# A change to a kernel

A Trainium2 kernel in raw Bass. Each change is traced through the code before it is run; then its result is given, and at the end why.

## The inputs

The reference program's inputs, by name, type and shape:

~~~text
r_dense_features: float32 [512, 128]
ids: int32 [512, 26]
tbl_0: float32 [1000, 128]
tbl_1: float32 [12500, 128]
tbl_2: float32 [1250, 128]
tbl_3: float32 [1000, 128]
tbl_4: float32 [1000, 128]
tbl_5: float32 [1000, 128]
tbl_6: float32 [125000, 128]
tbl_7: float32 [1000, 128]
tbl_8: float32 [1250, 128]
tbl_9: float32 [12500, 128]
tbl_10: float32 [1250, 128]
tbl_11: float32 [1000, 128]
tbl_12: float32 [12500, 128]
tbl_13: float32 [12500, 128]
tbl_14: float32 [12500, 128]
tbl_15: float32 [1000, 128]
tbl_16: float32 [12500, 128]
tbl_17: float32 [1000, 128]
tbl_18: float32 [1000, 128]
tbl_19: float32 [1000, 128]
tbl_20: float32 [12500, 128]
tbl_21: float32 [1000, 128]
tbl_22: float32 [1250, 128]
tbl_23: float32 [1250, 128]
tbl_24: float32 [1250, 128]
tbl_25: float32 [1250, 128]
W_top1: float32 [607, 512]
b_top1: float32 [512]
W_top2: float32 [512, 256]
b_top2: float32 [256]
W_top3: float32 [256, 1]
~~~

## The kernel

This version passes the check below.

~~~python
import itertools
from contextlib import ExitStack
import concourse.bass as bass
from concourse import mybir
BATCH = 512
FEATURES = 26
DIM = 128
TILE = 128
TILES = BATCH // TILE
HIDDEN1 = 512
HIDDEN2 = 256
SLOT_PITCH = 32
ONEHOT_TABLES = [0, 3, 4, 5, 7, 11, 15, 17, 18, 19, 21]
ONEHOT_ROWS = 1000
ROW_CHUNKS = 8
ROW_PARTS = ONEHOT_ROWS // ROW_CHUNKS
ROW_PIECES = [(0, 112), (112, ROW_PARTS)]
TABLE_BUFFERS = 3
ID_ROWS = 32
IDS_AHEAD = 2
SLOTS = FEATURES + 1
GATHERED_TABLES = [f for f in range(FEATURES) if f not in ONEHOT_TABLES]
N_ONEHOT = len(ONEHOT_TABLES)
N_GATHERED = len(GATHERED_TABLES)
DENSE_SLOT = N_ONEHOT
FIRST_GATHERED_SLOT = N_ONEHOT + 1
SLOT_FEATURE = ONEHOT_TABLES + [FEATURES] + GATHERED_TABLES
PAIR_CHUNKS = 4
BIAS_ROW = SLOTS
FULL_COPIES = [(0, 0, 4, 1), (1, 0, 23, 1), (2, 0, 8, 1), (3, 0, 0, 1)]
PAIR_COPIES = [(q, c, a, step, PAIR_CHUNKS, SLOTS if q == 0 else SLOT_PITCH) for q, c, a, step in FULL_COPIES]
PAIR_COPIES += [(1, 0, 8, 1, 4, 12), (2, 0, 19, 3, 1, 23), (0, 0, 16, 1, 3, 18), (2, 1, 20, 1, 3, 22)]
PAIR_COPIES += [(3, 0, 12, 1, 4, 16), (2, 0, 3, 1, 4, 8), (0, 0, 0, 2, 2, 3)]
def dlrm_tower(nc, gather_ids, onehot_ids, spread, tables, dense_t, w_pairs, w_dense, small, w2, identity,
               out):
    F32, I32 = mybir.dt.float32, mybir.dt.int32
    F16, F32R = mybir.dt.float16, mybir.dt.float32r
    ALU, ACT = mybir.AluOpType, mybir.ActivationFunctionType
    BATCH_T = 4
    BATCHES = -(-N_GATHERED // BATCH_T)
    BATCH_SIZE = [min(BATCH_T, N_GATHERED - BATCH_T * b) for b in range(BATCHES)]
    QUARTER = TILE // 4
    GATHERS_AHEAD, GATHERS_PER_TABLE = 4, 3
    LATER_GATHERS = GATHERS_AHEAD + GATHERS_PER_TABLE * (N_ONEHOT + 1)
    HELD_BY_DOTS = {40: 1, 46: 2, 52: 3}
    WARMING = 29
    WARMING_BETWEEN = 6
    CHUNKS1 = HIDDEN1 // 128
    CHUNKS2 = HIDDEN2 // 128
    ctx = ExitStack()
    with ctx:
        def sb(name, shape, dt=F32):
            return ctx.enter_context(nc.sbuf_tensor(name, shape, dt))
        def pb(name, shape):
            return ctx.enter_context(nc.psum_tensor(name, shape, F32))
        def sem(name):
            return ctx.enter_context(nc.semaphore(name))
        gather_idx = sb("gather_idx", [128, TILES, N_GATHERED], I32)
        rows = sb("rows", [128, 2, N_GATHERED, DIM])
        embT = sb("embT", [128, BATCH, SLOT_PITCH])
        pairs = sb("pairs", [128, 2, PAIR_CHUNKS, TILE])
        ident = sb("ident", [128, 128])
        ids_i = sb("ids_i", [ID_ROWS, BATCH], I32)
        ids_f = sb("ids_f", [128, BATCH], F16)
        spread_f = sb("spread_f", [128, N_ONEHOT * ROW_PARTS], F16)
        ids_h = sb("ids_h", [ROW_PARTS, N_ONEHOT, BATCH], F16)
        warmed = sb("warmed", [128, 128], F16)
        zeros = sb("zeros", [128, 128], F16)
        table = sb("table", [ROW_PARTS, TABLE_BUFFERS, ROW_CHUNKS, DIM])
        high = sb("high", [ROW_PARTS, 2, ROW_CHUNKS, DIM], F32R)
        low = sb("low", [ROW_PARTS, 2, ROW_CHUNKS, DIM], F32R)
        onehot = sb("onehot", [ROW_PARTS, 2, ROW_CHUNKS, BATCH], F32R)
        denseT = sb("denseT", [128, BATCH])
        wp = sb("wp", [128, PAIR_CHUNKS, HIDDEN1])
        wd = sb("wd", [128, 2, HIDDEN1])
        w2s = sb("w2s", [128, CHUNKS1, HIDDEN2])
        smalls = sb("smalls", [128, 2 * CHUNKS2])
        b2s, w3s = smalls[:, 0:CHUNKS2], smalls[:, CHUNKS2:2 * CHUNKS2]
        h1 = sb("h1", [128, 2, CHUNKS1, TILE])
        h2 = sb("h2", [128, 2, CHUNKS2, TILE])
        y = sb("y", [1, BATCH])
        turned = pb("turned", [128, BATCH_T, TILE])
        dots = pb("dots", [128, QUARTER, 2 * SLOT_PITCH])
        hidden = [pb(f"hidden{i}", [128, CHUNKS1, TILE]) for i in range(2)]
        last_layers = pb("last_layers", [128, 512])
        HALF_BATCH = BATCH // 2
        banks = [dots[:, 8 * i:8 * (i + 1), :].rearrange("p a b -> p (a b)") for i in range(4)]
        selected, relative = banks[0:2], banks[2:4]
        late = {N_ONEHOT - 2: last_layers[:, 0:HALF_BATCH],
                N_ONEHOT - 1: hidden[1][:, 0:2, :].rearrange("p a b -> p (a b)")}
        def hidden_block(t, m):
            if t == TILES - 1 and m >= CHUNKS1 // 2:
                return turned[:, m, :]
            return hidden[t % 2][:, m, :]
        gather_ids_loaded = sem("gather_ids_loaded")
        ident_loaded = sem("ident_loaded")
        spread_loaded = sem("spread_loaded")
        onehot_ids_loaded = sem("onehot_ids_loaded")
        first_loaded = [sem(f"first_loaded{i}") for i in range(2)]
        table_loaded = [sem(f"table_loaded{i}") for i in range(TABLE_BUFFERS)]
        mlp_loaded = sem("mlp_loaded")
        dense_loaded = sem("dense_loaded")
        gathered = [[sem(f"gathered{i}_{b}") for b in range(BATCHES)] for i in range(2)]
        zeros_ready = sem("zeros_ready")
        ids_padded = sem("ids_padded")
        spread_padded = sem("spread_padded")
        ids_converted = sem("ids_converted")
        ids_spread = sem("ids_spread")
        ids_relative = sem("ids_relative")
        high_ready = sem("high_ready")
        low_ready = sem("low_ready")
        onehot_ready = sem("onehot_ready")
        table_selected = sem("table_selected")
        table_placed = sem("table_placed")
        dense_placed = sem("dense_placed")
        weights_added = sem("weights_added")
        transposed = sem("transposed")
        batch_placed = [sem("batch_placed_act"), sem("batch_placed_dve")]
        pairs_filled = sem("pairs_filled")
        pads_zeroed = sem("pads_zeroed")
        dots_done = sem("dots_done")
        pairs_copied = [sem("pairs_copied_act"), sem("pairs_copied_dve")]
        layer1_done = sem("layer1_done")
        h1_ready = sem("h1_ready")
        layer2_done = sem("layer2_done")
        h2_ready = [sem("h2_ready_act"), sem("h2_ready_dve")]
        layer3_done = sem("layer3_done")
        y_ready = sem("y_ready")
        stored = sem("stored")
        HALF = ROW_CHUNKS // 2
        def parts(i):
            return [(0, HALF), (HALF, ROW_CHUNKS)] if i == 0 else [(0, ROW_CHUNKS)]
        def highs_to(i, chunk):
            return sum(len(parts(n)) for n in range(i)) + sum(first <= chunk for first, _ in parts(i))
        def lows_to(i, chunk):
            return 2 * i + 1 + chunk // HALF
        def loads_of(i):
            return i // TABLE_BUFFERS + (i % TABLE_BUFFERS > 0)
        NAMES = {"T": "table", "D": "dots", "C": "copies", "B": "batch", "P": "dense", "L": "layer1", "R": "relu1",
                 "M": "layer2", "Y": "layer3", "W": "warming"}
        STEPS = [(NAMES[w[0]], *map(int, w[1:].split("."))) for w in """
            T0 T1 B0.0 T2 B0.1 T3 B0.2 T4 B0.3 T5 B1.0 T6 T7 B1.1 T8 B1.2 T9.0 B1.3 T9.1 T9.2
            T10.0 B2.0 T9.3 T9.4 D0 C0.0 T10.1 T10.2 T10.3 T10.4 C0.1 P0 B2.1 P1 W14 B2.2
            D1 C1.0 B2.3 L0.0 L0.1 R0 C1.1 B3.0 M0 Y0
            D2 C2.0 L1.0 L1.1 R1 C2.1 B3.1 P2 M1 B3.2 Y1 B3.3
            D3 C3.0 L2.0 L2.1 R2 C3.1 P3 M2
            L3.0 Y2 L3.1 R3 M3 Y3""".split()]
        PLACERS = [0, 0, 0, 0, 0, 0, 0, 0, 1, 0, 1, 0, 1, 0, 1, 1]
        APART = 2 * BATCHES + 2
        def batch_no(t, b):
            return t * BATCHES + b
        def batch_placer(n):
            return PLACERS[n]
        def placed_by(engine, n):
            return sum(batch_placer(b) == engine for b in range(n))
        MLP_LOADS = [(smalls[:, :], small), (wd[:, :, :], w_dense), (w2s[:, :, :], w2)]
        MLP_LOADS += [(wp[:, c:last, :], w_pairs[:, c:last, :]) for c, last in ((0, 2), (2, PAIR_CHUNKS))]
        MLP_LOADED = 16 * len(MLP_LOADS)
        block = ctx.enter_context(nc.Block())
        @block.sync
        def _(sp):
            def load_rows(i, first, last, done):
                rows_of_part = tables[ONEHOT_TABLES[i]][:, :].rearrange("(p c) d -> p c d", c=ROW_CHUNKS)
                for a, b in ROW_PIECES:
                    sp.dma_start(table[a:b, i % TABLE_BUFFERS, first:last, :], rows_of_part[a:b, first:last, :]
                                 ).then_inc(done, 16)
            def load_table(i):
                if i >= TABLE_BUFFERS:
                    sp.wait_ge(low_ready, lows_to(i - TABLE_BUFFERS, ROW_CHUNKS - 1))
                load_rows(i, 0, ROW_CHUNKS, table_loaded[i % TABLE_BUFFERS])
            def load_weights(n):
                dst, src = MLP_LOADS[n]
                sp.dma_start(dst, src).then_inc(mlp_loaded, 16)
            sp.dma_start(spread_f[0:ID_ROWS, :], spread).then_inc(spread_loaded, 16)
            for n, (first, last) in enumerate(parts(0)):
                load_rows(0, first, last, first_loaded[n])
            load_table(1)
            load_table(2)
            sp.dma_start(ident[:, :], identity).then_inc(ident_loaded, 16)
            load_table(3)
            load_table(4)
            sp.dma_start(denseT[:, :], dense_t).then_inc(dense_loaded, 16)
            load_table(5)
            for n in range(len(MLP_LOADS)):
                load_table(6 + n)
                load_weights(n)
            sp.wait_ge(y_ready, TILES)
            sp.dma_start(out, y[0:1, :]).then_inc(stored, 16)
            sp.wait_ge(stored, 16)
        @block.gpsimd
        def _(pool):
            for start, end in ((ID_ROWS, 64), (64, 128)):
                nc.gpsimd.memset(spread_f[start:end, :], 0.0).then_inc(spread_padded, 1)
            pool.wait_ge(gather_ids_loaded, 16)
            for t in range(TILES):
                for n in range(N_GATHERED):
                    b = n // BATCH_T
                    k = t * N_GATHERED + n
                    if GATHERS_AHEAD + GATHERS_PER_TABLE <= k < LATER_GATHERS:
                        pool.wait_ge(table_selected, (k - GATHERS_AHEAD) // GATHERS_PER_TABLE)
                    if k in HELD_BY_DOTS:
                        pool.wait_ge(dots_done, HELD_BY_DOTS[k])
                    if t >= 2 and n % BATCH_T == 0:
                        pool.wait_ge(transposed, batch_no(t - 2, b) + 1)
                    pool.indirect_dma_start(
                        out=rows[:, t % 2, n, :], out_offset=None, in_=tables[GATHERED_TABLES[n]][:, :],
                        in_offset=bass.IndirectOffsetOnAxis(ap=gather_idx[:, t, n:n + 1], axis=0),
                    ).then_inc(gathered[t % 2][b], 16)
        def transposes_of(n):
            return last_layers[:, :].rearrange("p (a b) -> p a b", a=BATCH_T) if n == APART else turned
        def place_batch(eng, copy, engine, t, b):
            eng.wait_ge(transposed, batch_no(t, b) + 1)
            n, s = BATCH_SIZE[b], FIRST_GATHERED_SLOT + BATCH_T * b
            copy(embT[:, t * TILE:(t + 1) * TILE, s:s + n].rearrange("p b s -> p s b"),
                 transposes_of(batch_no(t, b))[:, 0:n, :]).then_inc(batch_placed[engine], 1)
        COPIES = [[(j, copy) for j in quarters for copy in PAIR_COPIES[0:4]] +
                  [(j, copy) for copy in PAIR_COPIES[4:] for j in quarters] for quarters in ((0, 1), (2, 3))]
        ALL = 2 * len(PAIR_COPIES)
        def copy_dots(eng, copy, engine, t, i):
            if i == 0:
                eng.wait_ge(dots_done, t + 1)
                if t == 0:
                    eng.wait_ge(pairs_filled, 1)
                if t >= 2:
                    eng.wait_ge(layer1_done, 2 * (t - 1))
            for n in range(ALL * i // 2, ALL * (i + 1) // 2):
                j, (q, c, column, step, columns, height) = COPIES[engine][n]
                first = SLOTS * (j % 2) + column
                source = dots[32 * j:32 * j + height, :, first:first + step * (columns - 1) + 1:step]
                under = [k for k in range(n) if COPIES[engine][k][0] == j and COPIES[engine][k][1][0] == q]
                if under:
                    eng.wait_ge(pairs_copied[engine], ALL * t + under[-1] + 1)
                copy(pairs[32 * q:32 * q + height, t % 2, c:c + columns, QUARTER * j:QUARTER * (j + 1)],
                     source.rearrange("p g c -> p c g")).then_inc(pairs_copied[engine], 1)
        @block.scalar
        def _(act):
            def copy(dst, src):
                return nc.scalar.copy(dst, src)
            def relate_ids(i):
                act.wait_ge(ids_spread, i + 1)
                nc.scalar.copy(ids_h[:, i, :], relative[i % 2][0:ROW_PARTS, :]).then_inc(ids_relative, 1)
            def split_high(i):
                for n, (first, last) in enumerate(parts(i)):
                    if i == 0:
                        act.wait_ge(first_loaded[n], 16 * len(ROW_PIECES))
                    else:
                        act.wait_ge(table_loaded[i % TABLE_BUFFERS], 16 * len(ROW_PIECES) * loads_of(i))
                    if i >= 2:
                        act.wait_ge(table_selected, i - 1)
                    nc.scalar.copy(high[:, i % 2, first:last, :], table[:, i % TABLE_BUFFERS, first:last, :]
                                   ).then_inc(high_ready, 1)
            def step(kind, t, i=0):
                if kind == "table" and i == 0:
                    if t + IDS_AHEAD < N_ONEHOT:
                        relate_ids(t + IDS_AHEAD)
                    if t + 2 < N_ONEHOT:
                        split_high(t + 2)
                    act.wait_ge(table_selected, t + 1)
                    samples = slice(0, HALF_BATCH if t in late else BATCH)
                    nc.scalar.copy(embT[:, samples, t], selected[t % 2][:, samples]).then_inc(table_placed, 1)
                elif kind == "table" and i == 4:
                    act.wait_ge(table_selected, t + 1 + len(late))
                    nc.scalar.copy(embT[:, HALF_BATCH:BATCH, t], late[t]).then_inc(table_placed, 1)
                elif kind == "batch" and batch_placer(batch_no(t, i)) == 0:
                    place_batch(act, copy, 0, t, i)
                elif kind == "copies":
                    copy_dots(act, copy, 0, t, i)
                elif kind == "relu1":
                    for n in range(2):
                        act.wait_ge(layer1_done, 2 * (t + 1) if t < TILES - 1 else 2 * t + 1 + n)
                        blocks = slice(CHUNKS1 // 2 * n, CHUNKS1 // 2 * (n + 1))
                        bank = turned if t == TILES - 1 and n == 1 else hidden[t % 2]
                        nc.scalar.activation(h1[:, t % 2, blocks, :], bank[:, blocks, :], ACT.Relu
                                             ).then_inc(h1_ready, 1)
                elif kind == "layer2":
                    act.wait_ge(layer2_done, CHUNKS2 * t + 1)
                    nc.scalar.activation(h2[:, t % 2, 0, :], last_layers[:, 0:TILE], ACT.Relu,
                                         bias=b2s[:, 0:1]).then_inc(h2_ready[0], 1)
            act.dma_start(ids_i[:, :], onehot_ids).then_inc(onehot_ids_loaded, 16)
            act.dma_start(gather_idx[:, :, :], gather_ids).then_inc(gather_ids_loaded, 16)
            act.wait_ge(zeros_ready, 1)
            nc.scalar.activation(warmed[:, :], zeros[:, :], ACT.Identity)
            act.wait_ge(onehot_ids_loaded, 16)
            nc.scalar.copy(ids_f[0:ID_ROWS, :], ids_i[:, :]).then_inc(ids_converted, 1)
            relate_ids(0)
            split_high(0)
            relate_ids(1)
            split_high(1)
            for s in STEPS:
                step(*s)
        @block.vector
        def _(dve):
            def copy(dst, src):
                return nc.vector.tensor_copy(dst, src)
            def make_onehot(i, first, last):
                if i >= 2:
                    dve.wait_ge(table_selected, i - 1)
                dve.wait_ge(ids_relative, i + 1)
                for c in range(first, last):
                    nc.vector.tensor_scalar(onehot[:, i % 2, c, :], ids_h[:, i, :], float(c),
                                            None, ALU.is_equal).then_inc(onehot_ready, 1)
            def split_low(i, n):
                first, last = HALF * n, HALF * (n + 1)
                dve.wait_ge(high_ready, highs_to(i, first))
                if i >= 2:
                    dve.wait_ge(table_selected, i - 1)
                nc.vector.tensor_tensor(low[:, i % 2, first:last, :], table[:, i % TABLE_BUFFERS, first:last, :],
                                        high[:, i % 2, first:last, :].bitcast(F32), ALU.subtract
                                        ).then_inc(low_ready, 1)
            def step(kind, t, i=0):
                if kind == "table" and i == 0:
                    if t + 1 < N_ONEHOT:
                        make_onehot(t + 1, 0, 2)
                        split_low(t + 1, 0)
                        make_onehot(t + 1, 2, HALF + 1)
                        split_low(t + 1, 1)
                        make_onehot(t + 1, HALF + 1, ROW_CHUNKS)
                    if t == 2:
                        dve.wait_ge(dense_loaded, 16)
                        nc.vector.tensor_copy(embT[:, :, DENSE_SLOT].rearrange("p (a g u) -> p a u g", u=2, g=QUARTER),
                                              denseT[:, :].rearrange("p (a u g) -> p a u g", u=2, g=QUARTER)
                                              ).then_inc(dense_placed, 1)
                    if t + 1 == N_ONEHOT:
                        dve.wait_ge(mlp_loaded, MLP_LOADED)
                        nc.vector.tensor_tensor(wd[:, 0, :], wd[:, 0, :], wd[:, 1, :], ALU.add
                                                ).then_inc(weights_added, 1)
                        nc.vector.memset(pairs[0:32, :, :, :], 1.0).then_inc(pairs_filled, 1)
                elif kind == "batch" and batch_placer(batch_no(t, i)) == 1:
                    place_batch(dve, copy, 1, t, i)
                elif kind == "copies":
                    copy_dots(dve, copy, 1, t, i)
                elif kind == "layer2":
                    dve.wait_ge(layer2_done, CHUNKS2 * (t + 1))
                    nc.vector.tensor_scalar(h2[:, t % 2, 1, :], hidden[t % 2][:, 0, :], b2s[:, 1:2], 0.0,
                                            ALU.add, ALU.max).then_inc(h2_ready[1], 1)
                elif kind == "layer3":
                    dve.wait_ge(layer3_done, t + 1)
                    nc.vector.tensor_copy(y[0:1, t * TILE:(t + 1) * TILE], last_layers[0:1, TILE:2 * TILE]
                                          ).then_inc(y_ready, 1)
            nc.vector.memset(zeros[:, :], 0.0).then_inc(zeros_ready, 1)
            for first, last in ((ID_ROWS, 64), (64, 128)):
                nc.vector.memset(ids_f[first:last, :], 0.0).then_inc(ids_padded, 1)
            nc.vector.memset(embT[:, :, SLOTS:SLOT_PITCH], 0.0).then_inc(pads_zeroed, 1)
            for n in range(2):
                make_onehot(0, HALF * n, HALF * (n + 1))
                split_low(0, n)
            for s in STEPS:
                step(*s)
        @block.tensor
        def _(pe):
            def cols(m):
                return slice(128 * m, 128 * (m + 1))
            def spread_ids(i):
                if i == 0:
                    pe.wait_ge(ids_padded, 2)
                    pe.wait_ge(spread_padded, 2)
                    pe.wait_ge(spread_loaded, 16)
                    pe.wait_ge(ids_converted, 1)
                if i >= 2:
                    pe.wait_ge(ids_relative, i - 1)
                nc.tensor.matmul(relative[i % 2][0:ROW_PARTS, :], spread_f[:, ROW_PARTS * i:ROW_PARTS * (i + 1)],
                                 ids_f[:, :], start=True, stop=True
                                 ).then_inc(ids_spread, 1)
            def warm(count):
                for _ in range(count):
                    nc.tensor.matmul(last_layers[:, 0:128], zeros[:, :], zeros[:, :], start=True, stop=True)
            def step(kind, t, i=0):
                if kind == "warming":
                    pe.wait_ge(table_placed, N_ONEHOT + 1)
                    warm(t)
                elif kind == "table" and i == 0:
                    if t + IDS_AHEAD < N_ONEHOT:
                        spread_ids(t + IDS_AHEAD)
                    if t >= 2:
                        pe.wait_ge(table_placed, t - 1)
                    samples = slice(0, HALF_BATCH if t in late else BATCH)
                    for first, after in ((0, HALF), (HALF, ROW_CHUNKS)):
                        order = [(part, c) for c in range(first, after) for part in (high, low)]
                        if t == 0:
                            order = [(part, c) for part in (high, low) for c in range(first, after)]
                        for part, c in order:
                            if c == first and part is high:
                                pe.wait_ge(high_ready, highs_to(t, c))
                            if c == first and part is low:
                                pe.wait_ge(low_ready, lows_to(t, c))
                            if part is high:
                                pe.wait_ge(onehot_ready, t * ROW_CHUNKS + c + 1)
                            last = nc.tensor.matmul(selected[t % 2][:, samples], part[:, t % 2, c, :],
                                                    onehot[:, t % 2, c, samples],
                                                    start=(part is high and c == 0),
                                                    stop=(part is low and c == ROW_CHUNKS - 1))
                    last.then_inc(table_selected, 1)
                elif kind == "table":
                    for c in (2 * i - 2, 2 * i - 1):
                        for part in (high, low):
                            last = nc.tensor.matmul(late[t], part[:, t % 2, c, :],
                                                    onehot[:, t % 2, c, HALF_BATCH:BATCH],
                                                    start=(part is high and c == 0),
                                                    stop=(part is low and c == ROW_CHUNKS - 1))
                    if i == 4:
                        last.then_inc(table_selected, 1)
                elif kind == "batch":
                    n = batch_no(t, i)
                    if n == 0:
                        pe.wait_ge(ident_loaded, 16)
                    pe.wait_ge(gathered[t % 2][i], 16 * BATCH_SIZE[i] * (t // 2 + 1))
                    if n == APART:
                        pe.wait_ge(table_placed, N_ONEHOT + 1)
                    elif n >= 1:
                        previous = n - 2 if n == APART + 1 else n - 1
                        placer = batch_placer(previous)
                        pe.wait_ge(batch_placed[placer], placed_by(placer, previous + 1))
                    for m in range(BATCH_SIZE[i]):
                        last = nc.tensor.transpose(transposes_of(n)[:, m, :], rows[:, t % 2, BATCH_T * i + m, :],
                                                   ident[:, :])
                    last.then_inc(transposed, 1)
                elif kind == "dots":
                    for engine in range(2):
                        pe.wait_ge(batch_placed[engine], placed_by(engine, batch_no(t + 1, 0)))
                    if t == 0:
                        pe.wait_ge(pads_zeroed, 1)
                        pe.wait_ge(dense_placed, 1)
                        pe.wait_ge(ids_relative, N_ONEHOT)
                        pe.wait_ge(table_placed, N_ONEHOT)
                    if t == HALF_BATCH // TILE:
                        pe.wait_ge(table_placed, N_ONEHOT + len(late))
                    if t >= 1:
                        for engine in range(2):
                            pe.wait_ge(pairs_copied[engine], ALL * t)
                    for g in range(QUARTER):
                        for h in range(2):
                            s = t * TILE + 2 * (QUARTER * h + g)
                            last = nc.tensor.matmul(dots[64 * h:64 * (h + 1), g, 0:2 * SLOTS],
                                                    embT[:, s:s + 2, :].rearrange("p u s -> p (u s)"),
                                                    embT[:, s:s + 2, 0:SLOTS], start=True, stop=True)
                    last.then_inc(dots_done, 1)
                elif kind == "dense":
                    if t == 0:
                        pe.wait_ge(mlp_loaded, MLP_LOADED)
                        pe.wait_ge(weights_added, 1)
                    if t == 1:
                        pe.wait_ge(table_placed, N_ONEHOT + len(late))
                    if t >= 2:
                        pe.wait_ge(h2_ready[1], t - 1)
                    if t == TILES - 1:
                        for engine in range(2):
                            pe.wait_ge(batch_placed[engine], placed_by(engine, batch_no(TILES, 0)))
                    for m in range(CHUNKS1):
                        nc.tensor.matmul(hidden_block(t, m), wd[:, 0, cols(m)], denseT[:, t * TILE:(t + 1) * TILE],
                                         start=(m == 0 or t == TILES - 1 and m == CHUNKS1 // 2), stop=False,
                                         skip_group_check=True)
                elif kind == "layer1":
                    if i == 0:
                        for engine in range(2):
                            pe.wait_ge(pairs_copied[engine], ALL * (t + 1))
                    for m in (2 * i, 2 * i + 1):
                        for c in range(PAIR_CHUNKS):
                            last = nc.tensor.matmul(hidden_block(t, m), wp[:, c, cols(m)], pairs[:, t % 2, c, :],
                                                    start=False, stop=(c == PAIR_CHUNKS - 1), skip_group_check=True)
                    last.then_inc(layer1_done, 1)
                elif kind == "layer2":
                    if t == 0:
                        placer = batch_placer(APART)
                        pe.wait_ge(batch_placed[placer], placed_by(placer, APART + 1))
                    else:
                        pe.wait_ge(y_ready, t)
                    half, results = CHUNKS1 // 2, (last_layers[:, 0:TILE], hidden[t % 2][:, 0, :])
                    order = [(m, c) for m in range(CHUNKS2) for c in range(CHUNKS1)]
                    if t == TILES - 1:
                        order.sort(key=lambda mc: mc[1] // half)
                    for m, c in order:
                        if m == 0 and c % half == 0:
                            pe.wait_ge(h1_ready, 2 * t + 1 + c // half)
                        last = nc.tensor.matmul(results[m], w2s[:, c, 128 * m:128 * (m + 1)],
                                                h1[:, t % 2, c, :], start=(c == 0), stop=(c == CHUNKS1 - 1))
                        if c == CHUNKS1 - 1:
                            last.then_inc(layer2_done, 1)
                elif kind == "layer3":
                    for c in range(CHUNKS2):
                        pe.wait_ge(h2_ready[c], t + 1)
                        last = nc.tensor.matmul(last_layers[0:1, TILE:2 * TILE], w3s[:, c:c + 1],
                                                h2[:, t % 2, c, :], start=(c == 0), stop=(c == CHUNKS2 - 1))
                    last.then_inc(layer3_done, 1)
            pe.wait_ge(zeros_ready, 1)
            warm(WARMING)
            for i in range(IDS_AHEAD):
                spread_ids(i)
                warm(WARMING_BETWEEN)
            for s in STEPS:
                step(*s)
def pair_row(a, b):
    a, b = min(a, b), max(a, b)
    if b == FEATURES:
        return DIM + a
    return DIM + FEATURES + a * (2 * FEATURES - a - 1) // 2 + b - a - 1
def kernel(**inputs):
    import numpy as np
    import concourse.bacc as bacc
    from concourse.bass_utils import run_bass_kernel_spmd
    ids = np.asarray(inputs["ids"])
    w1 = np.asarray(inputs["W_top1"])
    column = np.zeros((128, PAIR_CHUNKS), int)
    for q, c, a, step, columns, height in PAIR_COPIES:
        column[32 * q:32 * q + height, c:c + columns] = np.arange(a, a + step * columns, step)
    place, placed = np.full((128, PAIR_CHUNKS), w1.shape[0]), set()
    for p, c in itertools.product(range(128), range(PAIR_CHUNKS)):
        pair = frozenset((p % 32, int(column[p, c])))
        if p % 32 < SLOTS and len(pair) == 2 and pair not in placed:
            placed.add(pair)
            place[p, c] = pair_row(*(SLOT_FEATURE[k] for k in pair))
    assert len(placed) == SLOTS * (SLOTS - 1) // 2
    place[BIAS_ROW, 0] = w1.shape[0] + 1
    bias = np.asarray(inputs["b_top1"]).reshape(1, HIDDEN1)
    padded = np.concatenate([w1, np.zeros((1, HIDDEN1), w1.dtype), bias])
    spread = np.zeros((ID_ROWS, N_ONEHOT * ROW_PARTS), np.float16)
    for i in range(N_ONEHOT):
        spread[i, ROW_PARTS * i:ROW_PARTS * (i + 1)] = 1.0
        spread[N_ONEHOT, ROW_PARTS * i:ROW_PARTS * (i + 1)] = np.arange(0, -ONEHOT_ROWS, -ROW_CHUNKS)
    order = np.arange(BATCH).reshape(-1, 2, TILE // 4).transpose(0, 2, 1).reshape(-1)
    ids = ids[order]
    onehot_ids = np.zeros((ID_ROWS, BATCH), np.int32)
    onehot_ids[0:N_ONEHOT] = ids[:, ONEHOT_TABLES].T
    onehot_ids[N_ONEHOT] = 1
    arrays = {
        "gather_ids": ids[:, GATHERED_TABLES].reshape(TILES, TILE, N_GATHERED).transpose(1, 0, 2),
        "onehot_ids": onehot_ids,
        "spread": spread,
        "dense_t": np.asarray(inputs["r_dense_features"]).T,
        "w_pairs": padded[place],
        "w_dense": np.stack([w1[0:DIM], w1[w1.shape[0] - DIM:]], axis=1),
        "small": np.concatenate([np.asarray(inputs[n]).reshape(-1, 128).T for n in ("b_top2", "W_top3")], axis=1),
        "w2": np.asarray(inputs["W_top2"]).reshape(-1, 128, HIDDEN2).transpose(1, 0, 2),
        "identity": np.eye(128, dtype=np.float32),
    }
    arrays |= {f"tbl_{f}": np.asarray(inputs[f"tbl_{f}"]) for f in range(FEATURES)}
    arrays = {n: np.ascontiguousarray(a) for n, a in arrays.items()}
    nc = bacc.Bacc("TRN2", target_bir_lowering=False, num_devices=1)
    aps = {n: nc.dram_tensor(n, a.shape, mybir.dt.from_np(a.dtype), kind="ExternalInput").ap()
           for n, a in arrays.items()}
    out = nc.dram_tensor("out", (1, BATCH), mybir.dt.float32, kind="ExternalOutput").ap()
    dlrm_tower(nc, aps["gather_ids"], aps["onehot_ids"], aps["spread"], [aps[f"tbl_{f}"] for f in range(FEATURES)], aps["dense_t"], aps["w_pairs"], aps["w_dense"],
               aps["small"], aps["w2"], aps["identity"], out)
    r = run_bass_kernel_spmd(nc, [arrays], core_ids=[0])
    return r.results[0]["out"].reshape(BATCH, 1)
~~~

## The check

Each version is built for the chip and then run in the instruction-level simulator with its race detector on. The run must end, and the outputs must be finite and agree with the reference within bounds. A version can fail by a data race, a semaphore race, a deadlock, NaN or inf, wrong values, a read of memory that it has not written, or a refusal by the build. The simulator fills memory that was never written with NaN and refuses most reads of bytes that still belong to an earlier tile.

## Change 1, to the kernel above

~~~diff
--- before.py
+++ after.py
@@ -42,7 +42,7 @@
     QUARTER = TILE // 4
     GATHERS_AHEAD, GATHERS_PER_TABLE = 4, 3
     LATER_GATHERS = GATHERS_AHEAD + GATHERS_PER_TABLE * (N_ONEHOT + 1)
-    HELD_BY_DOTS = {40: 1, 46: 2, 52: 3}
+    HELD_BY_DOTS = {40: 1, 46: 2, 53: 3}
     WARMING = 29
     WARMING_BETWEEN = 6
     CHUNKS1 = HIDDEN1 // 128
@@ -92,6 +92,8 @@
             if t == TILES - 1 and m >= CHUNKS1 // 2:
                 return turned[:, m, :]
             return hidden[t % 2][:, m, :]
+        def second_block(t):
+            return hidden[t % 2][:, 0, :] if t == TILES - 1 else last_layers[:, 2 * TILE:3 * TILE]
         gather_ids_loaded = sem("gather_ids_loaded")
         ident_loaded = sem("ident_loaded")
         spread_loaded = sem("spread_loaded")
@@ -137,16 +139,17 @@
         def loads_of(i):
             return i // TABLE_BUFFERS + (i % TABLE_BUFFERS > 0)
         NAMES = {"T": "table", "D": "dots", "C": "copies", "B": "batch", "P": "dense", "L": "layer1", "R": "relu1",
-                 "M": "layer2", "Y": "layer3", "W": "warming"}
+                 "M": "layer2", "H": "relu2", "Y": "layer3", "V": "result", "W": "warming"}
         STEPS = [(NAMES[w[0]], *map(int, w[1:].split("."))) for w in """
             T0 T1 B0.0 T2 B0.1 T3 B0.2 T4 B0.3 T5 B1.0 T6 T7 B1.1 T8 B1.2 T9.0 B1.3 T9.1 T9.2
             T10.0 B2.0 T9.3 T9.4 D0 C0.0 T10.1 T10.2 T10.3 T10.4 C0.1 P0 B2.1 P1 W14 B2.2
-            D1 C1.0 B2.3 L0.0 L0.1 R0 C1.1 B3.0 M0 Y0
-            D2 C2.0 L1.0 L1.1 R1 C2.1 B3.1 P2 M1 B3.2 Y1 B3.3
-            D3 C3.0 L2.0 L2.1 R2 C3.1 P3 M2
-            L3.0 Y2 L3.1 R3 M3 Y3""".split()]
-        PLACERS = [0, 0, 0, 0, 0, 0, 0, 0, 1, 0, 1, 0, 1, 0, 1, 1]
+            D1 C1.0 B2.3 L0.0 L0.1 C1.1 B3.0 R0
+            D2 C2.0 B3.1 M0 L1.0 L1.1 C2.1 B3.2 P2 R1 H0 Y0 V0 B3.3 M1 H1
+            D3 C3.0 Y1 V1 L2.0 L2.1 R2 C3.1 P3 M2 H2
+            L3.0 Y2 V2 L3.1 R3 M3 H3 Y3 V3""".split()]
+        PLACERS = [0, 0, 0, 0, 0, 0, 0, 0, 1, 0, 1, 0, 1, 0, 0, 1]
         APART = 2 * BATCHES + 2
+        LAST_BATCH = TILES * BATCHES - 1
         def batch_no(t, b):
             return t * BATCHES + b
         def batch_placer(n):
@@ -207,7 +210,8 @@
                         in_offset=bass.IndirectOffsetOnAxis(ap=gather_idx[:, t, n:n + 1], axis=0),
                     ).then_inc(gathered[t % 2][b], 16)
         def transposes_of(n):
-            return last_layers[:, :].rearrange("p (a b) -> p a b", a=BATCH_T) if n == APART else turned
+            bank = {APART: last_layers[:, :], LAST_BATCH: banks[0]}.get(n)
+            return turned if bank is None else bank.rearrange("p (a b) -> p a b", a=BATCH_T)
         def place_batch(eng, copy, engine, t, b):
             eng.wait_ge(transposed, batch_no(t, b) + 1)
             n, s = BATCH_SIZE[b], FIRST_GATHERED_SLOT + BATCH_T * b
@@ -272,7 +276,7 @@
                         bank = turned if t == TILES - 1 and n == 1 else hidden[t % 2]
                         nc.scalar.activation(h1[:, t % 2, blocks, :], bank[:, blocks, :], ACT.Relu
                                              ).then_inc(h1_ready, 1)
-                elif kind == "layer2":
+                elif kind == "relu2":
                     act.wait_ge(layer2_done, CHUNKS2 * t + 1)
                     nc.scalar.activation(h2[:, t % 2, 0, :], last_layers[:, 0:TILE], ACT.Relu,
                                          bias=b2s[:, 0:1]).then_inc(h2_ready[0], 1)
@@ -329,11 +333,11 @@
                     place_batch(dve, copy, 1, t, i)
                 elif kind == "copies":
                     copy_dots(dve, copy, 1, t, i)
-                elif kind == "layer2":
+                elif kind == "relu2":
                     dve.wait_ge(layer2_done, CHUNKS2 * (t + 1))
-                    nc.vector.tensor_scalar(h2[:, t % 2, 1, :], hidden[t % 2][:, 0, :], b2s[:, 1:2], 0.0,
+                    nc.vector.tensor_scalar(h2[:, t % 2, 1, :], second_block(t), b2s[:, 1:2], 0.0,
                                             ALU.add, ALU.max).then_inc(h2_ready[1], 1)
-                elif kind == "layer3":
+                elif kind == "result":
                     dve.wait_ge(layer3_done, t + 1)
                     nc.vector.tensor_copy(y[0:1, t * TILE:(t + 1) * TILE], last_layers[0:1, TILE:2 * TILE]
                                           ).then_inc(y_ready, 1)
@@ -406,6 +410,9 @@
                     pe.wait_ge(gathered[t % 2][i], 16 * BATCH_SIZE[i] * (t // 2 + 1))
                     if n == APART:
                         pe.wait_ge(table_placed, N_ONEHOT + 1)
+                    elif n == LAST_BATCH:
+                        for engine in range(2):
+                            pe.wait_ge(pairs_copied[engine], ALL * t)
                     elif n >= 1:
                         previous = n - 2 if n == APART + 1 else n - 1
                         placer = batch_placer(previous)
@@ -441,7 +448,7 @@
                     if t == 1:
                         pe.wait_ge(table_placed, N_ONEHOT + len(late))
                     if t >= 2:
-                        pe.wait_ge(h2_ready[1], t - 1)
+                        pe.wait_ge(h1_ready, 2 * (t - 1))
                     if t == TILES - 1:
                         for engine in range(2):
                             pe.wait_ge(batch_placed[engine], placed_by(engine, batch_no(TILES, 0)))
@@ -464,7 +471,7 @@
                         pe.wait_ge(batch_placed[placer], placed_by(placer, APART + 1))
                     else:
                         pe.wait_ge(y_ready, t)
-                    half, results = CHUNKS1 // 2, (last_layers[:, 0:TILE], hidden[t % 2][:, 0, :])
+                    half, results = CHUNKS1 // 2, (last_layers[:, 0:TILE], second_block(t))
                     order = [(m, c) for m in range(CHUNKS2) for c in range(CHUNKS1)]
                     if t == TILES - 1:
                         order.sort(key=lambda mc: mc[1] // half)
~~~

### Trace

1. The hunks in order.
- `HELD_BY_DOTS`: the gather held for `dots_done` 3 moves from k = 52 to 53.
- `second_block(t)` is new: `last_layers[:, 256:384]` for t = 0..2, `hidden[1][:, 0, :]` for t = 3.
- `NAMES`/`STEPS`: H (relu2) and V (result) are split out of M and Y, and the tail is reordered.
- `PLACERS[14]` goes from 1 to 0. `LAST_BATCH` = 15.
- `transposes_of(15)` is `banks[0]`, one 2 KiB bank of `dots`.
- ACT and DVE: the second-layer relu runs at H. DVE reads `second_block(t)` and copies `y` at V.
- PE batch 15 waits for `pairs_copied` at ALL*3.
- PE dense t >= 2 waits for `h1_ready` 2*(t-1) instead of `h2_ready[1]`.
- PE layer2: result m = 1 goes to `second_block(t)`.

2. Gather hold. k = 53 is t = 3, n = 8 (45 + 8), the first gather of B3.2. `dots_done` reaches 3 in D2, which PE issues before B3.1 and B3.2. D2 needs the batches of t = 0..2, whose gathers have k <= 44. B3.1 (k = 49..52) no longer waits for dots, but its buffer wait `transposed >= batch_no(1,1)+1 = 6` stays. No cycle here.

3. `PLACERS`. Engine 0 places 0..7, 9, 11, 13, 14; engine 1 places 8, 10, 12, 15. The waits use `placed_by`, which reads the same list, and each engine issues its placements in batch order. B3.2 (n = 14) waits for batch 13, on engine 0: `placed_by(0,14)` = 11, reached by the eighth-to-eleventh ACT placements 7, 9, 11, 13. The semaphore counts match.

4. Batch 15 in `banks[0]`. Does the transpose overwrite dots still being copied? `pe.wait_ge(pairs_copied[engine], ALL * t)` with t = 3 requires all copies of tiles 0..2 on both engines. D3 comes later and waits for `placed_by(engine, 16)`, so the DVE read is finished before D3 writes the bank. C3 waits for `dots_done` 4. The shape is 8*64 = 512 columns as 4 x 128, with 3 transposes used. The wait for batch 14's placement disappears from B3.3, but that batch lives in `turned`, whose next writer is P3, and P3 waits for all 16 placements.

5. Dense. P2 writes `hidden[0]`. Its former users are R0 (read) and formerly the second result of M0. With that result moved, R0 is the only reader, and `h1_ready >= 2` covers it. P3 writes `hidden[1]` after `h1_ready >= 4`, which covers R1; M1's second result is no longer there.

6. Deadlock walk of the tail. PE: D2, B3.1, M0 (R0), L1.0, L1.1 (C2 does not gate; it needs `pairs_copied` 2*ALL), B3.2, P2, Y0 (needs H0), B3.3, M1 (`y_ready` 1), D3, Y1, L2. ACT: C2.0, C2.1, place 14, R1, H0, H1, C3.0. DVE: C2.0, C2.1, H0, V0, place 15, H1, C3.0, V1. Each wait points at an earlier PE item: R1 at L1.1, H0 at M0, V0 at Y0, H1 at M1. Y1 needs H1, which both engines issue before C3.0. The last rows are L3.0, Y2, V2, L3.1, R3, M3 (`y_ready` 3), H3, Y3, V3. No cycle found.

7. Accumulation bits. For t = 0..2, both results share bank `last_layers`. The order is all of m = 0, then all of m = 1, so the start of m = 1 clears bits only after group 0 has finished, and data stay. At t = 3 the groups interleave (`order.sort`), and there the second goes to `hidden[1]`, whose blocks 0 and 1 R3 has read (`h1_ready >= 7`). Values are therefore right.

8. Bank sharing between engines. The Trainium skill's PSUM page states that two engines touching one bank and quadrant at once collide even on disjoint columns, reads against reads included. Is ACT held off `last_layers` while PE writes m = 1? ACT: `act.wait_ge(layer2_done, CHUNKS2 * t + 1)`, then it reads `last_layers[:, 0:TILE]`. PE increments `layer2_done` after m = 0, c = 3, then issues four more matmuls into `last_layers[:, 256:384]`.
- t = 0: ACT reaches H0 after R1, which waits for `layer1_done` 4, from L1.1 behind M0. PE matmuls complete in order, so M0 has ended. That closes PE against ACT.
- t = 1: ACT's items before H1 are H0, R1 and batch 14. H0 finished before Y0, Y0 before V0, V0 before M1. So ACT waits idle at `layer2_done >= 3`. The third increment comes from M1's m = 0, and PE goes on with m = 1 in the same bank, all 128 partitions. Nothing orders the two.
- t = 2: the wait is 5; before H2 ACT runs C3.1 and R2, neither behind M2. The same overlap is open.
- t = 3: the second block is `hidden[1]`, apart.
In the earlier code m = 1 always went to `hidden`, so the early ACT wait was safe.

9. Two further pairs in that bank. DVE reads `last_layers[:, 256:384]` after `layer2_done` 2(t+1), with no order against ACT's read of columns 0..127: at t = 0 both may start together. Also, layer3 waits for `h2_ready[c]` one c at a time, so Y's c = 0 matmul writes `last_layers[0:1, 128:256]` after ACT alone, while DVE may still be reading columns 256..383; partition 0 is in quadrant 0 of both.

10. Remaining reuse. `h2[:, 0]` is rewritten by H2 after M2, which waits for `y_ready` 2, hence after Y0. `h1[:, 0]` is rewritten by R2 after `layer1_done` 6, behind M0 on PE. M1's start in `last_layers` waits for V0, which follows H0 on DVE, and Y0 needed ACT's H0. Byte overlaps are all closed.

11. Weighing. Dependencies, counts and values hold, and no byte is raced. The fault is the shared bank: in M1, ACT is already waiting and its read of `last_layers` opens while PE writes four more matmuls into the same bank and quadrants; Y's first matmul against the DVE read, and ACT against DVE, are possible further cases. A PSUM bank conflict is the expected first failure, unless the detector compares bytes only.

Verdict before the run: it fails with a data race (chance of passing: 27 in 100).

### Result

The version failed with a data race.

~~~text
PsumBankConflict: PSUM bank conflict (core 0): Activation READ(last_layers) and the earlier DVE READ(last_layers) both use PSUM bank 7, partitions 0-31, and nothing orders them: the earlier instruction is DVE instruction #187 and engine Activation is only synchronized with DVE instructions through #164.
Prior Instruction I-952 : DVE TensorScalarPtr wait:S[layer2_done]>=2 out=[dt.float32@h2_set+128:[[512, 128], [1, 128]]] in=[dt.float32@last_layers_set+256:[[512, 128], [1, 128]], dt.float32@smalls_set+1:[[4, 128], [1, 1]], 0] op0=AluOpType.add reverse0=False op1=AluOpType.max reverse1=False apply_transpose=False is_tensor_scalar_addr=False is_scalar_tensor_tensor=False is_tensor_tensor_scan=False negate_second_output=False  update:S[h2_ready_dve]++1
Current Instruction I-559 : ACT Activation wait:S[layer2_done]>=1 out=[dt.float32@h2_set:[[512, 128], [1, 128]]] in=[dt.float32@last_layers_set:[[512, 128], [1, 128]], dt.float32@smalls_set:[[4, 128], [1, 1]], 1, 0] func=ActivationFunctionType.Relu  update:S[h2_ready_act]++1
~~~

## Trying a fix

Step 9 found it: at t = 0, I-952 (layer2_done 2, columns 256..383) and I-559 (layer2_done 1, columns 0..127) share bank 7 unordered. ACT must wait for h2_ready[1]; this also closes step 8's matmul overlap and step 9's layer3 overlap.

~~~diff
--- before.py
+++ after.py
@@ -279,4 +279,6 @@
                 elif kind == "relu2":
                     act.wait_ge(layer2_done, CHUNKS2 * t + 1)
+                    if t < TILES - 1:
+                        act.wait_ge(h2_ready[1], t + 1)
                     nc.scalar.activation(h2[:, t % 2, 0, :], last_layers[:, 0:TILE], ACT.Relu,
                                          bias=b2s[:, 0:1]).then_inc(h2_ready[0], 1)
~~~

DVE waits for both layer2 groups, ACT then waits for DVE, and layer3's first matmul waits for ACT, so the four accesses to last_layers form a chain. At t = 3 the second block lies in hidden[1] and needs no wait. DVE reaches each relu2 without needing ACT's relu2 of that tile, so no cycle appears. A fault elsewhere in the reordered tail, hidden until now, remains the main risk. Chance of passing: 90 in 100.

The patched version passed the check.

The run confirms that the added order satisfies the check; the patched version was not run on a chip. The patch cures the fault and keeps the whole change, P2's `h1_ready` wait included. For t = 0..2 it gives up the overlap of ACT's read with DVE's read, and at t = 1 and 2 its overlap with the m = 1 matmuls; at t = 0 ACT already came after M0, through R1. The reverse order, DVE after ACT, would also need ACT to wait for both matmul groups at t = 1 and 2, and layer3's first matmul to wait for DVE at t = 0..2.

## Why change 1 failed

What decides is the bank, not the columns: by the Trainium skill's PSUM page, two engines in one bank and quadrant collide, reads against reads included. Before the change the second result lay in `hidden[t % 2][:, 0, :]`, a bank apart from `last_layers`, so the two relu reads needed no order between them.

A chip could give wrong results: by that page colliding reads mostly get wrong data, and the run ends with status 1004. Whether these two reads overlap in time on a chip was not tested.

The trace in hindsight. The forecast was right. Step 9 decided it, naming this pair: "no order against ACT's read of columns 0..127: at t = 0 both may start together".

Step 11 ranked it wrongly. "The fault is the shared bank: in M1" puts first ACT's read against PE's m = 1 matmuls at t = 1; the message reports ACT against DVE at t = 0, earlier.

Step 6 lists ACT as "C2.0, C2.1, place 14", leaving out place 13 (B3.1, `PLACERS[13]` = 0) between the copies; its no-cycle finding survives.

Step 2's "B3.1 (k = 49..52) no longer waits for dots" is too strong: its gathers still follow the hold at k = 46 (`dots_done` 2) in Pool's order, and only the hold for `dots_done` 3 has left k = 52. Its finding of no cycle stands.

The result settles step 11's doubt, "unless the detector compares bytes only": it compares banks. Step 8's M1 and M2 overlap and step 9's Y case were not reported by a run of their own; the patched version orders both, through ACT's wait for `h2_ready[1]` and layer3's existing wait for `h2_ready[0]`.

To carry over. When a change moves a result into a PSUM bank that already holds another live result, check every pair of different engines reading or writing the same quadrant of that bank, reads against reads included, for an order between them, by a direct wait or through a chain of waits, starting at the first trip.
